# A change to a kernel

A Trainium2 kernel in raw Bass. Each change is traced through the code before it is run; then its result is given, and at the end why.

## The inputs

From the reference program:

~~~python
kernel_name = 'mk_pixart_seq_d2_seqx_r4_0e4c78'
~~~

The reference program's inputs, by name, type and shape:

~~~text
x: float32 [4, 512, 256]
cond_1024: float32 [4, 256]
ctx_1024: float32 [4, 64, 256]
mask_BxS2_bf0: bool [4, 64]
L0_xcond_ada_w: float32 [256, 1536]
L0_xcond_ada_b: float32 [1536]
L0_xcond_qkv_w: float32 [256, 768]
L0_xcond_qkv_b: float32 [768]
L0_xcond_sa_proj_w: float32 [256, 256]
L0_xcond_sa_proj_b: float32 [256]
L0_xcond_q_w: float32 [256, 256]
L0_xcond_q_b: float32 [256]
L0_xcond_kv_w: float32 [256, 512]
L0_xcond_kv_b: float32 [512]
L0_xcond_ca_proj_w: float32 [256, 256]
L0_xcond_ca_proj_b: float32 [256]
L0_xcond_fc1_w: float32 [256, 1024]
L0_xcond_fc1_b: float32 [1024]
L0_xcond_fc2_w: float32 [1024, 256]
L0_xcond_fc2_b: float32 [256]
L1_xcond_W_mod: float32 [256, 1536]
L1_xcond_b_mod: float32 [1536]
L1_xcond_W_qkv: float32 [256, 768]
L1_xcond_b_qkv: float32 [768]
L1_xcond_W_proj: float32 [256, 256]
L1_xcond_b_proj: float32 [256]
L1_xcond_W_qc: float32 [256, 256]
L1_xcond_b_qc: float32 [256]
L1_xcond_W_kvc: float32 [256, 512]
L1_xcond_b_kvc: float32 [512]
L1_xcond_W_cproj: float32 [256, 256]
L1_xcond_b_cproj: float32 [256]
L1_xcond_W_mlp1: float32 [256, 1024]
L1_xcond_b_mlp1: float32 [1024]
L1_xcond_W_mlp2: float32 [1024, 256]
L1_xcond_b_mlp2: float32 [256]
~~~

## The kernel

This version passes the check below. Parts that the changes do not touch are left out, as marked.

~~~python
from contextlib import ExitStack
import concourse.bass as bass
from concourse import mybir
ALU = mybir.AluOpType
ACT = mybir.ActivationFunctionType
AX = mybir.AxisListType
F32 = mybir.dt.float32
BF16 = mybir.dt.bfloat16
U8 = mybir.dt.uint8
P = 128
B, N, D = 4, 512, 256
H, HD = 16, 16
S = 64
DF = 4 * D
TN = N // P
KC = D // P
MC = DF // P
G = 4
NG = H // G
HC = H // KC
EPS = 1e-6
SCALE = float(HD) ** -0.5
Q_TERMS = (0, 0, 1, 1, 0, 2)
K_TERMS = (0, 1, 0, 1, 2, 0)
ROWS = HD * len(Q_TERMS)
QK_ORDER = (0, 2, 1, 3)
AT_PROJ, AT_NORM2, AT_CROSS, AT_CROSS2, AT_CMROW, AT_ATTEND = 4, 8, 24, 26, 28, 32
AT_NORM3, AT_MLP2 = 44, 52
TILES = H * TN
AT_HALF2 = AT_MLP2 + (TILES - AT_MLP2) // TN * 2
QK_AT = (4, 6, 8, 10)
MROW_LAG = 4
LAYER = [
    dict(mod_w="L0_xcond_ada_w", mod_b="L0_xcond_ada_b", qkv_w="L0_xcond_qkv_w", qkv_b="L0_xcond_qkv_b",
# ... lines 35 to 42 left out
GELU = [ACT.Gelu, ACT.Gelu_apprx_tanh]
SHIFT_A, SCALE_A, GATE_A, SHIFT_M, SCALE_M, GATE_M = range(6)
def build(nc, a, out):
    ctx = ExitStack()
    with ctx:
        def sb(name, shape, dt=F32):
            t = ctx.enter_context(nc.sbuf_tensor(name, shape, dt))
            return t[tuple(slice(None) for _ in shape)]
        def sem(name):
            return ctx.enter_context(nc.semaphore(name))
        w_qk = sb("w_qk", [P, KC, 2 * D])
        w_v = sb("w_v", [P, KC, D])
        w_p = sb("w_p", [P, KC, D])
        w_q = sb("w_q", [P, KC, D])
        w_c = sb("w_c", [P, KC, D])
        w_1 = sb("w_1", [P, KC, DF])
        w_2 = sb("w_2", [P, MC, D])
        rows = sb("rows", [P, 5, D])
        b_v, b_p, b_c, b_2, b_cv = (rows[:, i, :] for i in range(5))
# ... lines 62 to 65 left out
        col1 = columns[:, 12:12 + MC]
        cols = columns[:, 12 + MC:]
        colq = sb("colq", [P, 4])
        modc = sb("modc", [P, 12, B])
        gate = sb("gate", [P, B, 2, D])
# ... lines 71 to 75 left out
        xn_b = sb("xn_b", [P, TN, D])
        xt_b = sb("xt_b", [P, KC, N])
# ... lines 78 to 84 left out
        hid = big[:, :, :, :].rearrange("p a b n -> p (a b) n")
# ... lines 86 to 99 left out
        mv = sb("mv", [P, TN, 2])
        rstd = sb("rstd", [P, TN])
        half = sb("half", [P, TN])
        rsum = sb("rsum", [P, TN, G])
        ident = sb("ident", [P, P])
# ... lines 105 to 120 left out
        A = ctx.enter_context(nc.psum_tensor("A", [P, 4, 512], F32))
        R = ctx.enter_context(nc.psum_tensor("R", [P, 2, 512], F32))
        OA = ctx.enter_context(nc.psum_tensor("OA", [P, 512], F32))
        MI = ctx.enter_context(nc.psum_tensor("MI", [P, 512], F32))
# ... lines 125 to 139 left out
        lnv_b = sem("lnv_b")
        lnr_b = sem("lnr_b")
        ln_b = sem("ln_b")
# ... lines 143 to 152 left out
        s_max = sem("s_max")
# ... lines 154 to 166 left out
        ot_full = sem("ot_full")
        ot_ready = sem("ot_ready")
        pj_full = sem("pj_full")
        x1 = sem("x1")
        xg1 = sem("xg1")
        xtb_full = sem("xtb_full")
        xtb_ready = sem("xtb_ready")
        cq_full = sem("cq_full")
# ... lines 175 to 189 left out
        cot_full = sem("cot_full")
        cot_ready = sem("cot_ready")
        cpj_full = sem("cpj_full")
        x2 = sem("x2")
        xg2 = sem("xg2")
        xtc_full = sem("xtc_full")
        xtc_ready = sem("xtc_ready")
        h_full = sem("h_full")
        h_ready = sem("h_ready")
        mo_full = sem("mo_full")
        x3 = sem("x3")
        xg3 = sem("xg3")
# ... lines 202 to 205 left out
        LPE, LACT, LDVE, LPOOL = 8, 3, 9, 7
# ... lines 207 to 214 left out
                def ld(dst, src):
                    e.dma_start(dst, src).then_inc(ld_w, 16)
# ... lines 217 to 237 left out
            def stack_cross_keys(L):
                e.wait_ge(lp_pool, LPOOL * L + 7)
                for c in range(KC):
                    for t, k in enumerate(K_TERMS):
                        e.dma_start(ckst[HD * t:HD * (t + 1), HC * c:HC * (c + 1), :],
                                    cpart[:, k, c, 0:B * S]).then_inc(lp_dma, 16)
            def stack_self(s):
                for i, j in enumerate(QK_ORDER):
                    c, dst, terms = j % 2, (qst, kst)[j // 2], (Q_TERMS, K_TERMS)[j // 2]
                    if s:
                        e.wait_ge(st_full, 32 * (s - 1) + 16 * (c + 1))
                    e.wait_ge(parts, 4 * s + i + 1)
                    for t, k in enumerate(terms):
                        e.dma_start(dst[HD * t:HD * (t + 1), HC * c:HC * (c + 1), :],
                                    part[:, k, j, :]).then_inc(stack[c], 16)
            def max_rows(s, g):
                e.wait_ge(mrow_ready, NG * s + g + 1)
                e.dma_start(qst[ROWS:ROWS + 3, G * g:G * (g + 1), :], mrow[:, g % 2, :]).then_inc(mrd[g], 16)
            def stack_cross(s):
                e.wait_ge(cst_full, NG * s)
                for c in range(KC):
                    e.wait_ge(cparts, KC * s + c + 1)
                    for t, k in enumerate(Q_TERMS):
                        e.dma_start(cqst[HD * t:HD * (t + 1), HC * c:HC * (c + 1), :],
                                    cpart[:, k, c, :]).then_inc(cstack, 16)
            def cross_max_rows(s):
                e.wait_ge(cmrow_ready, s + 1)
                e.dma_start(cqst[ROWS + 1:ROWS + 4, :, :], cmrow[:, :]).then_inc(cmrd, 16)
            def store(s):
                e.wait_ge(x3, 2 * (s + 1))
                e.dma_start(out[s - B].rearrange("(t p) d -> p t d", p=P), x[:, s - B, :, :]).then_inc(st_out, 16)
# ... lines 269 to 292 left out
        NLD = 22 * 16
        @block.gpsimd
        def _(e):
            n = [0]
            def link(ins):
                n[0] += 1
                ins.then_inc(c_pool, 1)
                e.wait_ge(c_pool, n[0])
            def constants():
                e.memset(ident[:, :], 0.0).then_inc(c_pool, 1)
                link(e.memset(identb[:, :], 0.0))
                n[0] += 1
# ... lines 305 to 311 left out
                link(e.memset(cv[0:S, :, :, HD:2 * HD], 1.0))
                link(e.memset(cv[S:P, :, :, 3 * HD:4 * HD], 1.0))
                link(e.memset(kst[ROWS:ROWS + 3, :, :], 1.0))
                link(e.memset(cqst[ROWS:ROWS + 4, :, :], 1.0))
                e.memset(ckst[ROWS:ROWS + 4, :, :], 1.0).then_inc(consts, 1)
                e.wait_ge(consts, 1)
            def power(v, r, vs, rs, target):
                e.wait_ge(vs, target)
                link(e.tensor_scalar(r, v, EPS, 1.0, ALU.add, ALU.mult))
                e.tensor_tensor(r, r, half[:, 0:r.shape[1]], ALU.pow).then_inc(rs, 1)
            def split(f, p0, p1, p2, done):
                link(e.tensor_scalar(p0, f, 1.0, 0.0, ALU.mult, ALU.add))
                link(e.tensor_tensor(f, f, p0, ALU.subtract))
                link(e.tensor_scalar(p1, f, 1.0, 0.0, ALU.mult, ALU.add))
                e.tensor_tensor(p2, f, p1, ALU.subtract).then_inc(done, 1)
            def prepare(L):
                if L:
                    e.wait_ge(cst_full, NG * B * L)
                    pass
                base = LPOOL * L
                if L:
                    e.wait_ge(lp_dve, LDVE * L + 4)
                    link(e.tensor_scalar(rstd[:, 0:2], mv[:, 0:2, 1], EPS, 1.0, ALU.add, ALU.mult))
                    e.tensor_tensor(rstd[:, 0:2], rstd[:, 0:2], half[:, 0:2], ALU.pow).then_inc(lp_pool, 5)
                else:
                    e.memset(rstd[:, 0:2], 1.0).then_inc(lp_pool, 5)
                for c in range(KC):
                    e.wait_ge(lp_act, LACT * L + 2 + c)
                    if L == 0 and c == 0:
                        pass
                    split(ckf[:, c, :], cpart[:, 0, c, 0:B * S], cpart[:, 1, c, 0:B * S], cpart[:, 2, c, 0:B * S], lp_pool)
            def self_parts(s):
                for i, j in enumerate(QK_ORDER):
                    e.wait_ge(qk_evac, 4 * s + i + 1)
                    if i == 0 and s:
                        e.wait_ge(stack0, 192 * s)
                        e.wait_ge(stack1, 192 * s)
                    split(qf[:, i % 2, :], part[:, 0, j, :], part[:, 1, j, :], part[:, 2, j, :], parts)
            def max_parts(s, g):
                e.wait_ge(s_max, 64 * s + 16 * (g + 1))
                if g == 0:
                    e.wait_ge(mrow_full, NG * s)
                f = nmax[:, g, :, :]
                link(e.tensor_scalar(mp[:, g, :, 0, :], f, 1.0, 0.0, ALU.mult, ALU.add))
                link(e.tensor_tensor(nres[:, :, :], f, mp[:, g, :, 0, :], ALU.subtract))
                link(e.tensor_scalar(mp[:, g, :, 1, :], nres[:, :, :], 1.0, 0.0, ALU.mult, ALU.add))
                link(e.tensor_tensor(mp[:, g, :, 2, :], nres[:, :, :], mp[:, g, :, 1, :], ALU.subtract))
                e.tensor_scalar(nres[:, :, :], f, 1.0, 0.0, ALU.mult, ALU.add).then_inc(nmparts, 1)
            def add_bias(s, b_row, gate_row, ready, target, done):
                e.wait_ge(ready, target)
                b = s % B
                if gate_row is not None:
                    link(e.tensor_tensor(gbt[:, :], gate_row, b_row, ALU.mult))
                    b_row = gbt[:, :]
                e.tensor_tensor(x[:, b, :, :], x[:, b, :, :], b_row.unsqueeze(1).broadcast_to([P, TN, D]),
                                ALU.add).then_inc(done, 1)
            constants()
            for L in range(2):
                prepare(L)
                def pre(s):
                    power(mv[:, :, 1], rstd[:, :], lnv_a, lnr_a, s + 1)
                    add_bias(s, b_p, gate[:, s % B, 0, :], ln_a, s + 1, xg1)
                    self_parts(s)
                pre(B * L)
                for g in range(NG):
                    max_parts(B * L, g)
                for s in range(B * L, B * L + B):
                    more = s % B < B - 1
                    if more:
                        pre(s + 1)
                    power(mv[:, :, 1], rstd[:, :], lnv_b, lnr_b, 2 * s + 1)
                    add_bias(s, b_c, None, ln_b, 2 * s + 1, xg2)
                    if more:
                        max_parts(s + 1, 0)
                        max_parts(s + 1, 1)
                    power(mv[:, :, 1], rstd[:, :], lnv_b, lnr_b, 2 * s + 2)
                    add_bias(s, b_2, gate[:, s % B, 1, :], ln_b, 2 * s + 2, xg3)
                    if more:
                        max_parts(s + 1, 2)
                        max_parts(s + 1, 3)
        @block.vector
        def _(e):
            n = [0]
            def link(ins):
                n[0] += 1
                ins.then_inc(c_dve, 1)
                e.wait_ge(c_dve, n[0])
            def statistics(src, vs):
                for t in range(TN):
                    ins = e.bn_stats(stat[:, t, :], src[:, t, :])
                link(ins)
                for t in range(TN):
                    ins = e.bn_aggr(mv[:, t, :], stat[:, t, :])
                ins.then_inc(vs, 1)
            def normalise(src, dst, vs, rs, done, k):
                e.wait_ge(vs, k)
                e.wait_ge(rs, k)
                for t in range(TN):
                    ins = e.tensor_scalar(dst[:, t, :], src[:, t, :], mv[:, t, 0:1], rstd[:, t:t + 1],
                                          ALU.subtract, ALU.mult)
                ins.then_inc(done, 1)
            def prepare(L):
                base = LDVE * L
                n_ = LAYER[L]
# ... lines 416 to 422 left out
                else:
                    e.wait_ge(h_ready, MC * B * L)
                    link(e.memset(ckst[ROWS:ROWS + 1, :, :], 0.0))
                def permute(dst, src):
                    return e.tensor_copy(dst.rearrange("p (j d h) -> p j d h", d=HD, h=HC),
                                         src.rearrange("p (j h d) -> p j d h", d=HD, h=HC))
# ... lines 429 to 435 left out
                if L == 0:
                    link(e.tensor_copy(csT[:, :, :], MI[:, 0:KC * B].rearrange("p (k b) -> p k b", k=KC)))
                    link(e.tensor_copy(csb[:, :, :, :], csT[:, :, :].unsqueeze(3).broadcast_to([P, KC, B, P])))
                e.tensor_copy(columns[:, :], MI[:, 256:256 + 20 + MC]).then_inc(lp_dve, 1)
                e.wait_ge(lp_dve, base + 1)
                link(e.tensor_scalar(colq[:, 0:2], cols[:, 0:2], SCALE, None, ALU.mult))
                e.tensor_scalar(colq[:, 2:4], cols[:, 4:6], SCALE, None, ALU.mult).then_inc(lp_dve, 1)
                e.wait_ge(lp_pe, LPE * L + 2)
                e.tensor_tensor(modc[:, :, :], MI[:, 0:12 * B].rearrange("p (j b) -> p j b", j=12),
# ... lines 445 to 481 left out
            def modulate(full, k, ready, dst, scale, shift, b, src):
                for c in range(KC):
                    e.wait_ge(full, k + c + 1)
                    e.tensor_scalar(dst[:, c, :], src[:, c, :], modc[:, 2 * scale + c, b:b + 1],
                                    modc[:, 2 * shift + c, b:b + 1], ALU.mult, ALU.add).then_inc(ready, 1)
            def pre(s):
                b = s % B
                if s == 0:
                    e.wait_ge(ld_x, 16)
                elif s >= B:
                    e.wait_ge(x3, 2 * (s - B + 1))
                e.wait_ge(xta_full, KC * s)
                statistics(x[:, b, :, :], lnv_a)
                normalise(x[:, b, :, :], xn_a, lnv_a, lnr_a, ln_a, s + 1)
                e.wait_ge(v_full, 2 * s)
                modulate(xta_full, KC * s, xta_ready, xt_a, SCALE_A, SHIFT_A, b, R)
            def values(s):
                e.wait_ge(av_done, 16 * s)
                for i in range(2):
                    e.wait_ge(v_full, 2 * s + i + 1)
                    e.tensor_tensor(vaug[:, 2 * i:2 * i + 2, :, 0:HD],
                                    R[:, i, :].rearrange("p (t h d) -> p t h d", t=2, h=H),
                                    b_v.rearrange("p (h d) -> p h d", h=H).unsqueeze(1).broadcast_to([P, 2, H, HD]),
                                    ALU.add).then_inc(v_ready, 1)
            def maxes(s, m0, m1):
                if s is None:
                    return
                if m0 == 0:
                    e.wait_ge(nmparts, NG * s)
                for m in range(m0, m1):
                    h, t = m // TN, m % TN
                    e.wait_ge(s_full, TILES * s + m + 1)
                    e.tensor_reduce(nmax[:, h // G, t, h % G:h % G + 1], R[:, m % 2, :], AX.X, ALU.max,
                                    negate=True).then_inc(s_max, 1)
            def unnormalised(s, g):
                e.wait_ge(av_done, 16 * s + 4 * (g + 1))
                if g >= 2:
                    e.wait_ge(ut_full, NG * s + g - 1)
                elif s:
                    e.wait_ge(cut_full, NG * s)
                e.tensor_copy(u[:, g % 2, :], OA[:, :]).then_inc(u_ready, 1)
            def out_norm(k, g, ut, on):
                e.wait_ge(ut, k + 1)
                m = MI[:, :].rearrange("p (t j d) -> p t j d", t=TN, j=G)
                link(e.reciprocal(rsum[:, :, :], m[:, :, :, HD]))
                dst = xn_b[:, :, HD * G * g:HD * G * (g + 1)].rearrange("p t (j d) -> p t j d", j=G)
                e.tensor_tensor(dst, m[:, :, :, 0:HD], rsum[:, :, :].unsqueeze(3).broadcast_to([P, TN, G, HD]),
                                ALU.mult).then_inc(on, 1)
            def residual(s, full, xg, xs, gate_row, banks, halves=(0, 1)):
                b = s % B
                e.wait_ge(xg, s + 1)
                for i in halves:
                    e.wait_ge(full, 2 * s + i + 1)
                    y = banks[:, i, :].rearrange("p (t n) -> p t n", t=2)
                    if gate_row is not None:
                        e.wait_ge(xs, 2 * s + i)
                        link(e.tensor_tensor(tmp[:, :, :], y, gate_row.unsqueeze(1).broadcast_to([P, 2, D]), ALU.mult))
                        y = tmp[:, :, :]
                    e.tensor_tensor(x[:, b, 2 * i:2 * i + 2, :], y, x[:, b, 2 * i:2 * i + 2, :], ALU.add).then_inc(xs, 1)
            def split(f, p0, p1, p2, done):
                link(e.tensor_copy(p0, f))
                link(e.tensor_tensor(f, f, p0, ALU.subtract))
                link(e.tensor_copy(p1, f))
                e.tensor_tensor(p2, f, p1, ALU.subtract).then_inc(done, 1)
            def cross_parts(s):
                e.wait_ge(cstack, 192 * s)
                e.wait_ge(lp_dma, 192 * (s // B + 1))
                for c in range(KC):
                    e.wait_ge(cq_evac, KC * s + c + 1)
                    split(qf[:, c, :], cpart[:, 0, c, :], cpart[:, 1, c, :], cpart[:, 2, c, :], cparts)
            def cross_max(s, t0):
                e.wait_ge(cmrow_full, s)
                for t in (t0, t0 + 1):
                    e.wait_ge(cs_full, TN * s + t + 1)
                    i = 2 * (t % 2)
                    e.tensor_reduce(cnmax[:, t, :], A[:, i:i + 2, :].rearrange("p i (h n) -> p (i h) n", n=S),
                                    AX.X, ALU.max, negate=True).then_inc(cs_max, 1)
            def cross_max_parts(s):
                e.wait_ge(cs_max, TN * (s + 1))
                f = cnmax[:, :, :]
                link(e.tensor_copy(cmp_[:, :, 0, :], f))
                link(e.tensor_tensor(cnres[:, :, :], f, cmp_[:, :, 0, :], ALU.subtract))
                link(e.tensor_copy(cmp_[:, :, 1, :], cnres[:, :, :]))
                e.tensor_tensor(cmp_[:, :, 2, :], cnres[:, :, :], cmp_[:, :, 1, :], ALU.subtract).then_inc(cnmparts, 1)
            for L in range(2):
# ... lines 567 to 570 left out
                for s in range(B * L, B * L + B):
                    b = s % B
                    nxt = s + 1 if b < B - 1 else None
                    if nxt is not None:
                        pre(nxt)
                    e.wait_ge(xtc_full, KC * s)
                    for g in range(NG):
                        unnormalised(s, g)
                        out_norm(NG * s + g, g, ut_full, on_ready)
                    maxes(nxt, 0, AT_PROJ)
                    residual(s, pj_full, xg1, x1, gate[:, b, 0, :], A[:, 2:4, :])
                    e.wait_ge(x1, 2 * (s + 1))
                    e.wait_ge(ot_full, KC * (s + 1))
                    statistics(x[:, b, :, :], lnv_b)
                    maxes(nxt, AT_PROJ, AT_NORM2)
                    normalise(x[:, b, :, :], xn_b, lnv_b, lnr_b, ln_b, 2 * s + 1)
                    cross_parts(s)
                    if nxt is not None:
                        values(nxt)
                    maxes(nxt, AT_NORM2, AT_CROSS)
                    cross_max(s, 0)
                    maxes(nxt, AT_CROSS, AT_CROSS2)
                    cross_max(s, 2)
                    cross_max_parts(s)
                    maxes(nxt, AT_CROSS2, AT_ATTEND)
                    e.wait_ge(xtb_full, KC * (s + 1))
                    for g in range(NG):
                        maxes(nxt, AT_ATTEND + 2 * g, AT_ATTEND + 2 * g + 2)
                        out_norm(NG * s + g, g, cut_full, con_ready)
                    residual(s, cpj_full, xg2, x2, None, A[:, 2:4, :])
                    e.wait_ge(x2, 2 * (s + 1))
                    e.wait_ge(cot_full, KC * (s + 1))
                    statistics(x[:, b, :, :], lnv_b)
                    maxes(nxt, AT_ATTEND + 2 * NG, AT_NORM3)
                    normalise(x[:, b, :, :], xn_b, lnv_b, lnr_b, ln_b, 2 * s + 2)
                    e.wait_ge(cpj_full, 2 * (s + 1))
                    modulate(xtc_full, KC * s, xtc_ready, xt_b, SCALE_M, SHIFT_M, b, A)
                    maxes(nxt, AT_NORM3, AT_HALF2)
                    residual(s, mo_full, xg3, x3, gate[:, b, 1, :], A[:, 0:2, :], (0,))
                    maxes(nxt, AT_HALF2, TILES)
                    residual(s, mo_full, xg3, x3, gate[:, b, 1, :], A[:, 0:2, :], (1,))
        @block.scalar
        def _(e):
            def prepare(L):
                if L == 0:
                    e.wait_ge(ld_c, 32)
                    e.activation(cs[:, :], cond[:, :], ACT.Silu).then_inc(lp_act, 1)
                else:
                    e.activation(colq[0:1, 3:4], colq[0:1, 3:4], ACT.Copy) if False else None
                for c in range(KC):
                    e.wait_ge(lp_pe, LPE * L + 7 + c)
                    if c == 0 and L == 0:
                        e.wait_ge(ld_w, NLD)
                    e.activation(ckf[:, c, :], R[:, c, 0:B * S], ACT.Identity, bias=cols[:, 6 + c:7 + c]).then_inc(lp_act, 1 if L == 0 or c == 0 else 2)
            def qk(s, i):
                j = QK_ORDER[i]
                if i == 0:
                    e.wait_ge(lp_dve, LDVE * (s // B) + 2)
                    e.wait_ge(cparts, KC * (s if s % B == 0 else s - 1))
                e.wait_ge(qk_full, 4 * s + i + 1)
                if i >= 2:
                    e.wait_ge(parts, 4 * s + i - 1)
                if j < 2:
                    ins = e.activation(qf[:, i % 2, :], R[:, i % 2, :], ACT.Identity, bias=colq[:, j:j + 1], scale=SCALE)
                else:
                    ins = e.activation(qf[:, i % 2, :], R[:, i % 2, :], ACT.Identity, bias=cols[:, j:j + 1])
                ins.then_inc(qk_evac, 1)
            def row(s, g):
                if s is None:
                    return
                k = NG * s + g
                e.wait_ge(mrow_full, k + 1)
                if k >= 2:
                    e.wait_ge(mrd[(k - 2) % NG], 16 * ((k - 2) // NG + 1))
                e.copy(mrow[:, g % 2, :], R[0:3 * G, 0, :]).then_inc(mrow_ready, 1)
            def exps(s, n):
                if n == 0:
                    e.wait_ge(mo_full, 2 * s)
                    if s % B == 0:
                        e.wait_ge(lp_pe, LPE * (s // B + 1))
                for m in (2 * n, 2 * n + 1):
                    e.wait_ge(st_full, 32 * s + m + 1)
                    if m >= 4:
                        e.wait_ge(av_done, 16 * s + (m - 4) // 2 + 1)
                    e.activation(big[:, m % 4, :, :], A[:, 2 - 2 * (m % 2):4 - 2 * (m % 2), :], ACT.Exp).then_inc(exp_done, 1)
            def copies(full, k, dst, ready, src, free, fk):
                e.wait_ge(free, fk)
                for c in range(KC):
                    e.wait_ge(full, k + c + 1)
                    e.copy(dst[:, c, :], src[:, c, :]).then_inc(ready, 1)
            def cross_q(s, nxt):
                e.wait_ge(parts, 4 * (s + 1 if nxt is None else nxt + 1))
                for c in range(KC):
                    e.wait_ge(cq_full, KC * s + c + 1)
                    e.activation(qf[:, c, :], A[:, 2 + c, :], ACT.Identity, bias=colq[:, 2 + c:3 + c],
                                 scale=SCALE).then_inc(cq_evac, 1)
            def cross(s, nxt):
                e.wait_ge(cmrow_full, s + 1)
                e.wait_ge(cmrd, 16 * s)
                e.copy(cmrow[:, :], MI[0:3 * H, :]).then_inc(cmrow_ready, 1)
                e.wait_ge(av_done, 16 * (s + 1))
                e.wait_ge(ut_full, NG * (s + 1))
                for g in range(NG + 1):
                    if g < NG:
                        e.wait_ge(cst_full, NG * s + g + 1)
                        i = 2 * (g % 2)
                        e.activation(big[:, g, :, :], A[:, i:i + 2, :], ACT.Exp).then_inc(cexp_done, 1)
                    if g:
                        e.wait_ge(cav_done, NG * s + g)
                        if g > 2:
                            e.wait_ge(cut_full, NG * s + g - 2)
                        e.copy(u[:, (g - 1) % 2, :], OA[:, :]).then_inc(cu_ready, 1)
                    if 2 * (g - 1) == 32 + MROW_LAG - AT_ATTEND:
                        row(nxt, 1)
            def gelu(s):
                e.wait_ge(cav_done, NG * (s + 1))
                for m in range(MC):
                    e.wait_ge(h_full, MC * s + m + 1)
                    e.activation(hid[:, m, :], A[:, m % 4, :], GELU[s // B], bias=col1[:, m:m + 1]).then_inc(h_ready, 1)
            for L in range(2):
                prepare(L)
                for i in range(4):
                    qk(B * L, i)
                for g in range(NG - 1):
                    row(B * L, g)
                for s in range(B * L, B * L + B):
                    nxt = s + 1 if s % B < B - 1 else None
                    for n in range(16):
                        exps(s, n)
                        if n == 1:
                            row(s, NG - 1)
                        if nxt is not None and n in QK_AT:
                            qk(nxt, QK_AT.index(n))
                    copies(ot_full, KC * s, xt_b, ot_ready, A, h_full, MC * s)
                    copies(xtb_full, KC * s, xt_b, xtb_ready, A, pj_full, 2 * (s + 1))
                    cross_q(s, nxt)
                    row(nxt, 0)
                    cross(s, nxt)
                    copies(cot_full, KC * s, xt_b, cot_ready, A, cq_full, KC * (s + 1))
                    gelu(s)
                    row(nxt, 2)
        @block.tensor
        def _(e):
            def mm(o, l, r, start=True, stop=True):
                return e.matmul(o, l, r, start=start, stop=stop, skip_group_check=True)
            def prepare(L):
                if L == 0:
                    e.wait_ge(lp_act, 1)
                    e.wait_ge(consts, 1)
                    for k in range(KC):
                        ins = e.transpose(MI[:, k * B:(k + 1) * B], cs[:, k * P:(k + 1) * P], ident[0:B, 0:B])
                else:
                    e.wait_ge(con_ready, NG * B * L)
                    e.wait_ge(c_dve, 0)
                e.wait_ge(ld_w, NLD * (L + 1))
                e.transpose(MI[:, 256:256 + 12 + MC], colr[:, :], ident[0:12 + MC, 0:12 + MC])
                e.wait_ge(lp_cols, L + 1)
                e.transpose(MI[:, 268 + MC:276 + MC], colpp[:, :], ident[0:8, 0:8]).then_inc(lp_pe, 1)
                e.wait_ge(lp_dve, LDVE * L + 1)
                for j in range(12):
                    for k in range(KC):
                        ins = mm(MI[:, j * B:(j + 1) * B], w_mod[:, k, j * P:(j + 1) * P], csT[:, k, :],
                                 k == 0, k == KC - 1)
                ins.then_inc(lp_pe, 1)
                for b in range(B):
                    for i, m in enumerate((GATE_A, GATE_M)):
                        for k in range(KC):
                            ins = mm(A[:, b, i * D:(i + 1) * D], csb[:, k, b, :], w_mod[:, k, m * D:(m + 1) * D],
                                     k == 0, k == KC - 1)
                ins.then_inc(lp_pe, 1)
                e.wait_ge(lp_dve, LDVE * L + 5)
                for k in range(KC):
                    for i in range(2):
                        ins = e.transpose(R[:, k, i * P:(i + 1) * P], cxn[:, i, k * P:(k + 1) * P], ident[:, :])
                ins.then_inc(lp_pe, 1)
                e.wait_ge(lp_dve, LDVE * L + 6)
                for b in range(B):
                    for o in (0, S):
                        for k in range(KC):
                            ins = mm(A[o:o + S, b, 0:D], cxT[:, k, b * S:(b + 1) * S], w_kv[:, k, D:2 * D],
                                     k == 0, k == KC - 1)
                    if b % 2:
                        ins.then_inc(lp_pe, 1)
                for c in range(KC):
                    for k in range(KC):
                        ins = mm(R[:, c, 0:B * S], w_ck[:, k, c * P:(c + 1) * P], cxT[:, k, :],
                                 k == 0, k == KC - 1)
                    ins.then_inc(lp_pe, 1)
            def transposes(src, dst, full):
                for c in range(KC):
                    for t in range(TN):
                        ins = e.transpose(dst[:, c, t * P:(t + 1) * P], src[:, t, c * P:(c + 1) * P], ident[:, :])
                    ins.then_inc(full, 1)
            def rows_out(src, w, dst, full, kc):
                for i in range(2):
                    for t in (2 * i, 2 * i + 1):
                        for k in range(kc):
                            ins = mm(dst[:, i, (t % 2) * D:(t % 2 + 1) * D], src[:, k, t * P:(t + 1) * P], w[:, k, :],
                                     k == 0, k == kc - 1)
                    ins.then_inc(full, 1)
            def norm_rows(s):
                e.wait_ge(ln_a, s + 1)
                e.wait_ge(s_max, TILES * s)
                e.wait_ge(mrow_ready, NG * s)
                if s % B == 0:
                    e.wait_ge(lp_act, LACT * (s // B + 1))
                transposes(xn_a, R, xta_full)
            def qk(s, i):
                e.wait_ge(xta_ready, KC * (s + 1))
                if i >= 2:
                    e.wait_ge(qk_evac, 4 * s + i - 1)
                for k in range(KC):
                    ins = mm(R[:, i % 2, :], w_qk[:, k, QK_ORDER[i] * P:(QK_ORDER[i] + 1) * P], xt_a[:, k, :],
                             k == 0, k == KC - 1)
                ins.then_inc(qk_full, 1)
            def values(s):
                e.wait_ge(qk_evac, 4 * (s + 1))
                if s % B:
                    e.wait_ge(s_max, TILES * s + AT_NORM2)
                rows_out(xt_a, w_v, R, v_full, KC)
            def scores_rows(s, m0, m1):
                if s is None:
                    return
                if m0 == 0:
                    e.wait_ge(qk_evac, 4 * (s + 1))
                if m0 == (AT_NORM2 if s % B else 0):
                    e.wait_ge(v_ready, 2 * (s + 1))
                for m in range(m0, m1):
                    h, t = m // TN, m % TN
                    if m % (TILES // KC) == 0:
                        e.wait_ge(stack[h // HC], 192 * (s + 1))
                    if m >= 2:
                        e.wait_ge(s_max, TILES * s + m - 1)
                    if m % 16 == MROW_LAG and m > 16:
                        max_row(s, m // 16 - 1)
                        e.wait_ge(mrow_ready, NG * s + m // 16)
                    mm(R[:, m % 2, :], qst[0:ROWS, h, t * P:(t + 1) * P], kst[0:ROWS, h, :]).then_inc(s_full, 1)
            def max_row(s, g):
                if g == NG - 1:
                    e.wait_ge(s_max, TILES * (s + 1))
                e.wait_ge(nmparts, NG * s + g + 1)
                for t in range(TN):
                    ins = mm(R[0:3 * G, 0, t * P:(t + 1) * P], mp[:, g, t, :, :].rearrange("p a b -> p (a b)"), identb[:, :])
                ins.then_inc(mrow_full, 1)
            def un_transpose(k, g, ur, ut, free):
                e.wait_ge(ur, k + 1)
                for f, v in free:
                    e.wait_ge(f, v)
                for t in range(TN):
                    ins = e.transpose(MI[:, t * P:(t + 1) * P], u[:, g % 2, t * P:(t + 1) * P], ident[:, :])
                ins.then_inc(ut, 1)
            def attend(s, nxt):
                def st(g, kc):
                    for i in range(2):
                        m = 32 * s + 2 * (4 * g + kc) + i
                        if m % 32 >= 2:
                            e.wait_ge(exp_done, m - 1)
                        elif m % 32 == 1:
                            e.wait_ge(x3, 2 * s)
                        for j in (2 * i, 2 * i + 1):
                            h = G * g + j
                            ins = mm(A[:, (j + 2) % 4, :], kst[0:ROWS + 3, h, kc * P:(kc + 1) * P], qst[0:ROWS + 3, h, :])
                        ins.then_inc(st_full, 1)
                def av(g, kc):
                    e.wait_ge(exp_done, 32 * s + 2 * (4 * g + kc) + 2)
                    if kc == 0:
                        if g:
                            e.wait_ge(u_ready, NG * s + g)
                        else:
                            e.wait_ge(cu_ready, NG * s)
                    for j in range(G):
                        ins = mm(OA[32 * j:32 * j + 32, :], vaug[:, kc, G * g + j, :], big[:, 2 * (kc % 2) + j // 2, j % 2, :],
                                 kc == 0, kc == TN - 1)
                    ins.then_inc(av_done, 1)
# ... lines 845 to 862 left out
                        last = (g, kc)
                av(*last)
                un_transpose(NG * s + NG - 1, NG - 1, u_ready, ut_full, [(on_ready, NG * s + NG - 1)])
            def post_self(s, nxt):
                e.wait_ge(on_ready, NG * (s + 1))
                e.wait_ge(exp_done, 32 * (s + 1))
                transposes(xn_b, A, ot_full)
                scores_rows(nxt, 0, AT_PROJ)
                e.wait_ge(ot_ready, KC * (s + 1))
                rows_out(xt_b, w_p, A[:, 2:4, :], pj_full, KC)
            def cross(s, nxt):
                b = s % B
                scores_rows(nxt, AT_PROJ, AT_NORM2)
                e.wait_ge(ln_b, 2 * s + 1)
                transposes(xn_b, A, xtb_full)
                e.wait_ge(xtb_ready, KC * (s + 1))
                e.wait_ge(x1, 2 * (s + 1))
                for c in range(KC):
                    for k in range(KC):
                        ins = mm(A[:, 2 + c, :], w_q[:, k, c * P:(c + 1) * P], xt_b[:, k, :], k == 0, k == KC - 1)
                    ins.then_inc(cq_full, 1)
                if nxt is not None:
                    values(nxt)
                scores_rows(nxt, AT_NORM2, AT_CROSS)
                e.wait_ge(cstack, 192 * (s + 1))
                e.wait_ge(cq_evac, KC * (s + 1))
                e.wait_ge(lp_dma, 192 * (s // B + 1))
                for t in range(TN):
                    if t == 2:
                        scores_rows(nxt, AT_CROSS, AT_CROSS2)
# ... lines 893 to 907 left out
                def st(g):
                    if g >= 2:
                        e.wait_ge(cexp_done, NG * s + g - 1)
                    for j in range(G):
                        o = S * (j % 2)
                        ins = mm(A[o:o + S, 2 * (g % 2) + j // 2, :], ckst[:, G * g + j, b * S:(b + 1) * S], cqst[:, G * g + j, :])
                    ins.then_inc(cst_full, 1)
                def av(g):
                    e.wait_ge(cexp_done, NG * s + g + 1)
                    if g:
                        e.wait_ge(cu_ready, NG * s + g)
                    else:
                        e.wait_ge(u_ready, NG * (s + 1))
                    for i in range(2):
                        ins = mm(OA[S * i:S * (i + 1), :], cv[:, b, 2 * g + i, :], big[:, g, i, :])
                    ins.then_inc(cav_done, 1)
# ... lines 924 to 927 left out
                    av(g)
                    scores_rows(nxt, AT_ATTEND + 2 * g, AT_ATTEND + 2 * g + 2)
                    un_transpose(NG * s + g, g, cu_ready, cut_full,
                                 [(con_ready, NG * s + g)] if g else [(cmrow_ready, s + 1)])
                e.wait_ge(con_ready, NG * (s + 1))
                e.wait_ge(cexp_done, NG * (s + 1))
                transposes(xn_b, A, cot_full)
                e.wait_ge(cot_ready, KC * (s + 1))
                rows_out(xt_b, w_c, A[:, 2:4, :], cpj_full, KC)
                scores_rows(nxt, AT_ATTEND + 2 * NG, AT_NORM3)
            def mlp(s, nxt):
                e.wait_ge(ln_b, 2 * s + 2)
                transposes(xn_b, A, xtc_full)
                e.wait_ge(xtc_ready, KC * (s + 1))
                e.wait_ge(x2, 2 * (s + 1))
                for m in range(MC):
                    if m >= 4:
                        e.wait_ge(h_ready, MC * s + m - 3)
                    for k in range(KC):
                        ins = mm(A[:, m % 4, :], w_1[:, k, m * P:(m + 1) * P], xt_b[:, k, :], k == 0, k == KC - 1)
                    ins.then_inc(h_full, 1)
                    scores_rows(nxt, AT_NORM3 + m, AT_NORM3 + m + 1)
                e.wait_ge(h_ready, MC * (s + 1))
                for t in range(TN):
                    for k in range(MC):
                        ins = mm(A[:, t // 2, (t % 2) * D:(t % 2 + 1) * D], hid[:, k, t * P:(t + 1) * P], w_2[:, k, :],
                                 k == 0, k == MC - 1)
                    if t % 2:
                        ins.then_inc(mo_full, 1)
                    m = AT_MLP2 + (TILES - AT_MLP2) // TN * t
                    scores_rows(nxt, m, m + (TILES - AT_MLP2) // TN)
# ... lines 959 to 971 left out
_INS = ["x", "cond_1024", "ctx_1024", "mask_BxS2_bf0"] + [n for layer in LAYER for n in layer.values()]
def kernel(**inputs):
# ... lines 974 to 979 left out
    for name in _INS:
        v = _np.ascontiguousarray(inputs[name])
        arrays[f"in_{name}_dram"] = v
        args[name] = nc.dram_tensor(f"in_{name}_dram", v.shape, _mybir.dt.from_np(v.dtype), kind="ExternalInput").ap()
    o = nc.dram_tensor("out_0_dram", (B, N, D), _mybir.dt.float32, kind="ExternalOutput").ap()
# ... lines 985 to 988 left out
~~~

## The check

Each version is built for the chip and then run in the instruction-level simulator with its race detector on. The run must end, and the outputs must be finite and agree with the reference within bounds. A version can fail by a data race, a semaphore race, a deadlock, NaN or inf, wrong values, a read of memory that it has not written, or a refusal by the build. The simulator fills memory that was never written with NaN and refuses most reads of bytes that still belong to an earlier tile.

## Change 1, to the kernel above

~~~diff
--- before.py
+++ after.py
@@ -25,7 +25,7 @@
 ROWS = HD * len(Q_TERMS)
 QK_ORDER = (0, 2, 1, 3)
 AT_PROJ, AT_NORM2, AT_CROSS, AT_CROSS2, AT_CMROW, AT_ATTEND = 4, 8, 24, 26, 28, 32
-AT_NORM3, AT_MLP2 = 44, 52
+AT_HALFQ, AT_NORM3, AT_HALFM, AT_MLP2 = 10, 42, 44, 52
 TILES = H * TN
 AT_HALF2 = AT_MLP2 + (TILES - AT_MLP2) // TN * 2
 QK_AT = (4, 6, 8, 10)
@@ -315,6 +315,10 @@
                 link(e.memset(cqst[ROWS:ROWS + 4, :, :], 1.0))
                 e.memset(ckst[ROWS:ROWS + 4, :, :], 1.0).then_inc(consts, 1)
                 e.wait_ge(consts, 1)
+            def power_halves(k):
+                for i in range(2):
+                    ts = slice(2 * i, 2 * i + 2)
+                    power(mv[:, ts, 1], rstd[:, ts], lnv_b, lnr_b, k + i + 1)
             def power(v, r, vs, rs, target):
                 e.wait_ge(vs, target)
                 link(e.tensor_scalar(r, v, EPS, 1.0, ALU.add, ALU.mult))
@@ -379,13 +383,13 @@
                     more = s % B < B - 1
                     if more:
                         pre(s + 1)
-                    power(mv[:, :, 1], rstd[:, :], lnv_b, lnr_b, 2 * s + 1)
-                    add_bias(s, b_c, None, ln_b, 2 * s + 1, xg2)
+                    power_halves(4 * s)
+                    add_bias(s, b_c, None, ln_b, 4 * s + 2, xg2)
                     if more:
                         max_parts(s + 1, 0)
                         max_parts(s + 1, 1)
-                    power(mv[:, :, 1], rstd[:, :], lnv_b, lnr_b, 2 * s + 2)
-                    add_bias(s, b_2, gate[:, s % B, 1, :], ln_b, 2 * s + 2, xg3)
+                    power_halves(4 * s + 2)
+                    add_bias(s, b_2, gate[:, s % B, 1, :], ln_b, 4 * s + 4, xg3)
                     if more:
                         max_parts(s + 1, 2)
                         max_parts(s + 1, 3)
@@ -396,17 +400,17 @@
                 n[0] += 1
                 ins.then_inc(c_dve, 1)
                 e.wait_ge(c_dve, n[0])
-            def statistics(src, vs):
-                for t in range(TN):
+            def statistics(src, vs, ts=range(TN)):
+                for t in ts:
                     ins = e.bn_stats(stat[:, t, :], src[:, t, :])
                 link(ins)
-                for t in range(TN):
+                for t in ts:
                     ins = e.bn_aggr(mv[:, t, :], stat[:, t, :])
                 ins.then_inc(vs, 1)
-            def normalise(src, dst, vs, rs, done, k):
+            def normalise(src, dst, vs, rs, done, k, ts=range(TN)):
                 e.wait_ge(vs, k)
                 e.wait_ge(rs, k)
-                for t in range(TN):
+                for t in ts:
                     ins = e.tensor_scalar(dst[:, t, :], src[:, t, :], mv[:, t, 0:1], rstd[:, t:t + 1],
                                           ALU.subtract, ALU.mult)
                 ins.then_inc(done, 1)
@@ -578,33 +582,40 @@
                         unnormalised(s, g)
                         out_norm(NG * s + g, g, ut_full, on_ready)
                     maxes(nxt, 0, AT_PROJ)
-                    residual(s, pj_full, xg1, x1, gate[:, b, 0, :], A[:, 2:4, :])
+                    residual(s, pj_full, xg1, x1, gate[:, b, 0, :], A[:, 2:4, :], (0,))
+                    e.wait_ge(x1, 2 * s + 1)
+                    statistics(x[:, b, :, :], lnv_b, (0, 1))
+                    residual(s, pj_full, xg1, x1, gate[:, b, 0, :], A[:, 2:4, :], (1,))
+                    e.wait_ge(ot_full, 2 * (s + 1))
+                    normalise(x[:, b, :, :], xn_b, lnv_b, lnr_b, ln_b, 4 * s + 1, (0, 1))
                     e.wait_ge(x1, 2 * (s + 1))
-                    e.wait_ge(ot_full, KC * (s + 1))
-                    statistics(x[:, b, :, :], lnv_b)
+                    statistics(x[:, b, :, :], lnv_b, (2, 3))
                     maxes(nxt, AT_PROJ, AT_NORM2)
-                    normalise(x[:, b, :, :], xn_b, lnv_b, lnr_b, ln_b, 2 * s + 1)
+                    normalise(x[:, b, :, :], xn_b, lnv_b, lnr_b, ln_b, 4 * s + 2, (2, 3))
+                    maxes(nxt, AT_NORM2, AT_HALFQ)
                     cross_parts(s)
                     if nxt is not None:
                         values(nxt)
-                    maxes(nxt, AT_NORM2, AT_CROSS)
+                    maxes(nxt, AT_HALFQ, AT_CROSS)
                     cross_max(s, 0)
                     maxes(nxt, AT_CROSS, AT_CROSS2)
                     cross_max(s, 2)
                     cross_max_parts(s)
                     maxes(nxt, AT_CROSS2, AT_ATTEND)
-                    e.wait_ge(xtb_full, KC * (s + 1))
+                    e.wait_ge(xtb_full, 2 * (s + 1))
                     for g in range(NG):
                         maxes(nxt, AT_ATTEND + 2 * g, AT_ATTEND + 2 * g + 2)
                         out_norm(NG * s + g, g, cut_full, con_ready)
-                    residual(s, cpj_full, xg2, x2, None, A[:, 2:4, :])
+                    residual(s, cpj_full, xg2, x2, None, A[:, 2:4, :], (0,))
+                    e.wait_ge(x2, 2 * s + 1)
+                    statistics(x[:, b, :, :], lnv_b, (0, 1))
+                    residual(s, cpj_full, xg2, x2, None, A[:, 2:4, :], (1,))
+                    e.wait_ge(cot_full, 2 * (s + 1))
+                    normalise(x[:, b, :, :], xn_b, lnv_b, lnr_b, ln_b, 4 * s + 3, (0, 1))
                     e.wait_ge(x2, 2 * (s + 1))
-                    e.wait_ge(cot_full, KC * (s + 1))
-                    statistics(x[:, b, :, :], lnv_b)
+                    statistics(x[:, b, :, :], lnv_b, (2, 3))
                     maxes(nxt, AT_ATTEND + 2 * NG, AT_NORM3)
-                    normalise(x[:, b, :, :], xn_b, lnv_b, lnr_b, ln_b, 2 * s + 2)
-                    e.wait_ge(cpj_full, 2 * (s + 1))
-                    modulate(xtc_full, KC * s, xtc_ready, xt_b, SCALE_M, SHIFT_M, b, A)
+                    normalise(x[:, b, :, :], xn_b, lnv_b, lnr_b, ln_b, 4 * s + 4, (2, 3))
                     maxes(nxt, AT_NORM3, AT_HALF2)
                     residual(s, mo_full, xg3, x3, gate[:, b, 1, :], A[:, 0:2, :], (0,))
                     maxes(nxt, AT_HALF2, TILES)
@@ -653,11 +664,22 @@
                     if m >= 4:
                         e.wait_ge(av_done, 16 * s + (m - 4) // 2 + 1)
                     e.activation(big[:, m % 4, :, :], A[:, 2 - 2 * (m % 2):4 - 2 * (m % 2), :], ACT.Exp).then_inc(exp_done, 1)
-            def copies(full, k, dst, ready, src, free, fk):
+            def copies(full, k, ready, free, fk):
                 e.wait_ge(free, fk)
-                for c in range(KC):
-                    e.wait_ge(full, k + c + 1)
-                    e.copy(dst[:, c, :], src[:, c, :]).then_inc(ready, 1)
+                for i in range(2):
+                    h = slice(i * N // 2, (i + 1) * N // 2)
+                    e.wait_ge(full, k + i + 1)
+                    e.copy(xt_b[:, :, h], A[:, i, :].rearrange("p (c n) -> p c n", c=KC)).then_inc(ready, 1)
+            def modulated(s):
+                e.wait_ge(cpj_full, 2 * (s + 1))
+                for i in range(2):
+                    h = slice(i * N // 2, (i + 1) * N // 2)
+                    e.wait_ge(xtc_full, 2 * s + i + 1)
+                    for c in range(KC):
+                        ins = e.activation(xt_b[:, c, h], A[:, i, c * N // 2:(c + 1) * N // 2], ACT.Identity,
+                                           bias=modc[:, 2 * SHIFT_M + c, s % B:s % B + 1],
+                                           scale=modc[:, 2 * SCALE_M + c, s % B:s % B + 1])
+                    ins.then_inc(xtc_ready, 1)
             def cross_q(s, nxt):
                 e.wait_ge(parts, 4 * (s + 1 if nxt is None else nxt + 1))
                 for c in range(KC):
@@ -686,7 +708,7 @@
                 e.wait_ge(cav_done, NG * (s + 1))
                 for m in range(MC):
                     e.wait_ge(h_full, MC * s + m + 1)
-                    e.activation(hid[:, m, :], A[:, m % 4, :], GELU[s // B], bias=col1[:, m:m + 1]).then_inc(h_ready, 1)
+                    e.activation(hid[:, m, :], A[:, (m + 2) % 4, :], GELU[s // B], bias=col1[:, m:m + 1]).then_inc(h_ready, 1)
             for L in range(2):
                 prepare(L)
                 for i in range(4):
@@ -701,12 +723,13 @@
                             row(s, NG - 1)
                         if nxt is not None and n in QK_AT:
                             qk(nxt, QK_AT.index(n))
-                    copies(ot_full, KC * s, xt_b, ot_ready, A, h_full, MC * s)
-                    copies(xtb_full, KC * s, xt_b, xtb_ready, A, pj_full, 2 * (s + 1))
+                    copies(ot_full, 2 * s, ot_ready, h_full, MC * s)
+                    copies(xtb_full, 2 * s, xtb_ready, pj_full, 2 * (s + 1))
                     cross_q(s, nxt)
                     row(nxt, 0)
                     cross(s, nxt)
-                    copies(cot_full, KC * s, xt_b, cot_ready, A, cq_full, KC * (s + 1))
+                    copies(cot_full, 2 * s, cot_ready, cq_full, KC * (s + 1))
+                    modulated(s)
                     gelu(s)
                     row(nxt, 2)
         @block.tensor
@@ -761,8 +784,16 @@
                     for t in range(TN):
                         ins = e.transpose(dst[:, c, t * P:(t + 1) * P], src[:, t, c * P:(c + 1) * P], ident[:, :])
                     ins.then_inc(full, 1)
-            def rows_out(src, w, dst, full, kc):
+            def transpose_half(src, i, full):
+                for c in range(KC):
+                    for t in (2 * i, 2 * i + 1):
+                        o = c * N // 2 + (t % 2) * P
+                        ins = e.transpose(A[:, i, o:o + P], src[:, t, c * P:(c + 1) * P], ident[:, :])
+                ins.then_inc(full, 1)
+            def rows_out(src, w, dst, full, kc, ready=None, target=0):
                 for i in range(2):
+                    if ready is not None:
+                        e.wait_ge(ready, target + i + 1)
                     for t in (2 * i, 2 * i + 1):
                         for k in range(kc):
                             ins = mm(dst[:, i, (t % 2) * D:(t % 2 + 1) * D], src[:, k, t * P:(t + 1) * P], w[:, k, :],
@@ -786,14 +817,14 @@
             def values(s):
                 e.wait_ge(qk_evac, 4 * (s + 1))
                 if s % B:
-                    e.wait_ge(s_max, TILES * s + AT_NORM2)
+                    e.wait_ge(s_max, TILES * s + AT_HALFQ)
                 rows_out(xt_a, w_v, R, v_full, KC)
             def scores_rows(s, m0, m1):
                 if s is None:
                     return
                 if m0 == 0:
                     e.wait_ge(qk_evac, 4 * (s + 1))
-                if m0 == (AT_NORM2 if s % B else 0):
+                if m0 == (AT_HALFQ if s % B else 0):
                     e.wait_ge(v_ready, 2 * (s + 1))
                 for m in range(m0, m1):
                     h, t = m // TN, m % TN
@@ -866,24 +897,29 @@
             def post_self(s, nxt):
                 e.wait_ge(on_ready, NG * (s + 1))
                 e.wait_ge(exp_done, 32 * (s + 1))
-                transposes(xn_b, A, ot_full)
+                for i in range(2):
+                    transpose_half(xn_b, i, ot_full)
                 scores_rows(nxt, 0, AT_PROJ)
-                e.wait_ge(ot_ready, KC * (s + 1))
-                rows_out(xt_b, w_p, A[:, 2:4, :], pj_full, KC)
+                rows_out(xt_b, w_p, A[:, 2:4, :], pj_full, KC, ot_ready, 2 * s)
             def cross(s, nxt):
                 b = s % B
                 scores_rows(nxt, AT_PROJ, AT_NORM2)
-                e.wait_ge(ln_b, 2 * s + 1)
-                transposes(xn_b, A, xtb_full)
-                e.wait_ge(xtb_ready, KC * (s + 1))
-                e.wait_ge(x1, 2 * (s + 1))
-                for c in range(KC):
-                    for k in range(KC):
-                        ins = mm(A[:, 2 + c, :], w_q[:, k, c * P:(c + 1) * P], xt_b[:, k, :], k == 0, k == KC - 1)
-                    ins.then_inc(cq_full, 1)
+                for i in range(2):
+                    e.wait_ge(ln_b, 4 * s + i + 1)
+                    transpose_half(xn_b, i, xtb_full)
+                    if i == 0:
+                        scores_rows(nxt, AT_NORM2, AT_HALFQ)
+                    e.wait_ge(xtb_ready, 2 * s + i + 1)
+                    e.wait_ge(x1, 2 * (s + 1))
+                    h = slice(i * N // 2, (i + 1) * N // 2)
+                    for c in range(KC):
+                        for k in range(KC):
+                            ins = mm(A[:, 2 + c, h], w_q[:, k, c * P:(c + 1) * P], xt_b[:, k, h], k == 0, k == KC - 1)
+                        if i:
+                            ins.then_inc(cq_full, 1)
                 if nxt is not None:
                     values(nxt)
-                scores_rows(nxt, AT_NORM2, AT_CROSS)
+                scores_rows(nxt, AT_HALFQ, AT_CROSS)
                 e.wait_ge(cstack, 192 * (s + 1))
                 e.wait_ge(cq_evac, KC * (s + 1))
                 e.wait_ge(lp_dma, 192 * (s // B + 1))
@@ -931,22 +967,34 @@
                                  [(con_ready, NG * s + g)] if g else [(cmrow_ready, s + 1)])
                 e.wait_ge(con_ready, NG * (s + 1))
                 e.wait_ge(cexp_done, NG * (s + 1))
-                transposes(xn_b, A, cot_full)
-                e.wait_ge(cot_ready, KC * (s + 1))
-                rows_out(xt_b, w_c, A[:, 2:4, :], cpj_full, KC)
+                for i in range(2):
+                    transpose_half(xn_b, i, cot_full)
+                rows_out(xt_b, w_c, A[:, 2:4, :], cpj_full, KC, cot_ready, 2 * s)
                 scores_rows(nxt, AT_ATTEND + 2 * NG, AT_NORM3)
             def mlp(s, nxt):
-                e.wait_ge(ln_b, 2 * s + 2)
-                transposes(xn_b, A, xtc_full)
-                e.wait_ge(xtc_ready, KC * (s + 1))
-                e.wait_ge(x2, 2 * (s + 1))
-                for m in range(MC):
-                    if m >= 4:
+                for i in range(2):
+                    e.wait_ge(ln_b, 4 * s + i + 3)
+                    transpose_half(xn_b, i, xtc_full)
+                    if i == 0:
+                        scores_rows(nxt, AT_NORM3, AT_HALFM)
+                    e.wait_ge(xtc_ready, 2 * s + i + 1)
+                    e.wait_ge(x2, 2 * (s + 1))
+                    h = slice(i * N // 2, (i + 1) * N // 2)
+                    for m in range(3):
+                        for k in range(KC):
+                            ins = mm(A[:, (m + 2) % 4, h], w_1[:, k, m * P:(m + 1) * P], xt_b[:, k, h],
+                                     k == 0, k == KC - 1)
+                        if i:
+                            ins.then_inc(h_full, 1)
+                for m in range(3, MC):
+                    if m > 3:
                         e.wait_ge(h_ready, MC * s + m - 3)
                     for k in range(KC):
-                        ins = mm(A[:, m % 4, :], w_1[:, k, m * P:(m + 1) * P], xt_b[:, k, :], k == 0, k == KC - 1)
+                        ins = mm(A[:, (m + 2) % 4, :], w_1[:, k, m * P:(m + 1) * P], xt_b[:, k, :], k == 0, k == KC - 1)
                     ins.then_inc(h_full, 1)
-                    scores_rows(nxt, AT_NORM3 + m, AT_NORM3 + m + 1)
+                    if m > 3:
+                        m_ = AT_HALFM + (AT_MLP2 - AT_HALFM) // 4 * (m - 4)
+                        scores_rows(nxt, m_, m_ + (AT_MLP2 - AT_HALFM) // 4)
                 e.wait_ge(h_ready, MC * (s + 1))
                 for t in range(TN):
                     for k in range(MC):
~~~

### Trace

1. Hunks in order.
 - Constants: AT_HALFQ=10, AT_NORM3 44→42, AT_HALFM=44, AT_MLP2=52.
 - Pool: `power_halves` on `mv`/`rstd` columns 0:2 and 2:4. Targets for lnv_b/lnr_b/ln_b go from 2 to 4 per sample.
 - Vector: `statistics` and `normalise` take `ts`; residuals are split; `maxes` points move; `modulate` of xt_b leaves this engine.
 - Scalar: `copies` works per token half from bank i of A. New `modulated` reads modc and A and increments xtc_ready. `gelu` reads bank (m+2)%4.
 - Tensor: `transpose_half` writes A[:, i]. `rows_out` waits per half. The q projection and the first three MLP columns run in halves. Score slots move.

2. Layout of `transpose_half`. For i=1, c=1, t=3: o = 256+128 = 384, bank 1. The copy views bank 1 as (c n) with n=256, so c=1, n=128:256 lands in xt_b[:, 1, 384:512], which is token tile 3. `rows_out` reads `src[:, k, t * P:(t + 1) * P]`, tile 3 at 384. For i=0, c=0, t=0 the offset is 0 everywhere. `modulated` reads A[:, i, 256c:256c+256] into xt_b[:, c, h]; the shapes are [P,256] on both sides. Layout agrees.

3. Semaphore totals. lnv_b, lnr_b and ln_b each rise four times per sample. For s=0 the targets are 1,2 then 3,4; for s=3, 13..16; for s=7, 29..32. Pool uses `k + i + 1` with k=4s and 4s+2, so it matches. add_bias waits ln_b 4s+2 and 4s+4, after both halves. ot_full, xtb_full, cot_full and xtc_full get one increment per half, 2 per sample, so unchanged waits such as `e.wait_ge(xtc_full, KC * s)` keep their meaning. cq_full fires only at i=1, once per c: still 2. h_full: three at i=1, then m=3..7: 8.

4. Does half statistics read x or mv too early? Residual (0,) increments x1 to 2s+1, awaited before bn_stats on tiles 0,1. bn_stats is linked before bn_aggr. `normalise` for (0, 1) waits lnv_b and lnr_b 4s+1. Statistics of (2, 3) follows a wait for x1 2s+2. Pool writes rstd[:, 2:4] only after lnv_b 4s+2, which comes behind `pre(nxt)`'s reads on a strict FIFO Vector queue. `half[:, 0:r.shape[1]]` becomes width 2, filled. Pool adds b_c to x only after ln_b 4s+2, so after both normalisations have read it. Nothing overlaps.

5. xn_b reuse. normalise (0,1) comes after `e.wait_ge(ot_full, 2 * (s + 1))`; the later one follows cot_full 2(s+1). Cross out_norm follows xtb_full 2(s+1). The next sample's out_norm follows xtc_full 2s at its own s, i.e. all transposes of the previous one. The removed modulate's xtc_full waits are therefore not missed there.

6. xt_b reuse. ot copies wait h_full 8s (previous w_1 products finished). xtb copies wait pj_full 2(s+1), cot copies cq_full 2(s+1), modulated waits cpj_full 2(s+1). Apart from the ot copies of a layer's first sample, each names the last matmul reader of both halves. In the q loop, half 0 is read by Tensor before Scalar writes half 1, which is at other columns.

7. PSUM banks around attention projection. Transposes use banks 0 and 1, output 2 and 3. Scalar may copy bank 0 while Tensor writes bank 1. Residual (0,) reads bank 2 while Tensor fills bank 3. The xtb transpose into bank 0 follows the ot_ready 2s+2 wait inside rows_out. The q products into banks 2,3 follow x1 2(s+1). Half 1 of bank 2 starts a group after half 0's has closed with k==1, so clearing the written bits on that bank costs nothing; the Trainium skill says the clear touches bits, not data. cross_q reads bank 2 only after c=0 at i=1.

8. PSUM banks in the MLP. m=0,1,2 go to banks 2,3,0; m=3 to bank 1. Bank 0 holds the transposed half 0: is it still being read? `e.wait_ge(xtc_ready, 2 * s + i + 1)` comes first, so modulated has read it. The i=1 transpose goes to bank 1, distinct. m=3 has no h_ready wait, but xtc_ready 2s+2 was awaited, so bank 1 is free. m=4 to bank 2 waits h_ready 8s+1, gelu m=0 on bank 2; m=7 to bank 1 waits 8s+4, gelu m=3 on bank 1. Gelu m=0 can read bank 2 while Tensor writes 3, 0, 1 only. w_2 output into banks 0,1 waits all eight. Banks 2,3 first used: x2 2(s+1) awaited. The next attend's printed st m=0 uses banks 2,3, whose gelu readers have finished; m=1 waits x3.

9. modc moved to Scalar: written before read? Vector writes it in prepare between lp_dve steps 2 and 4; Tensor awaits lp_dve +5 later and Scalar's xtc_full descends from Tensor and from ln_b. Rewriting for L=1: Vector waits h_ready 32, and Scalar increments that in gelu behind modulated on its FIFO. Activation computes func(scale*in+bias) with [P,1] pointers, same formula as mult then add. PSUM reads and SBUF writes are legal for Scalar.

10. Deadlock, first half. Tensor: scores 4..7, ln_b 4s+1, transpose, scores 8,9. m=4 needs s_max 3, m=5 needs 4; Vector has passed maxes(0,4). m=6 needs 5, which comes from maxes(4,8), placed after normalise (0,1) and statistics (2,3). Those need only pj_full, ot_full and Pool's lnr_b, none of which depends on scores 6,7. Pool gets there after pre(s+1), whose inputs are from attend. Then m=8,9 need s_max 7,8, given by maxes(4,8). Vector's normalise (2,3) waits Pool 4s+2, then maxes(8,10), giving 10, which `values` awaits. cross_parts needs cq_evac, and Tensor reaches i=1 by ln_b 4s+2 alone with Scalar's copies. `scores_rows(nxt, 10, 24)` begins with v_ready, supplied by Vector's values. No cycle.

11. R banks: scores 8,9 run before values; values waits s_max 64s+10, so both reduced. m0 == 10 waits v_ready, so R has been evacuated.

12. Deadlock, second half. Scores 40,41 need s_max 39,40, from the g-loop maxes. ln_b 4s+3 needs Pool, which first does max_parts 0 and 1, needing s_max 32: reached. Scores 42,43 need s_max 41,42, from maxes(40,42), placed before normalise 4s+4. Afterwards m=4..7 give m_=44,46,48,50, up to 52; Vector's maxes(42,58) covers these. At m=52 max_row 2 needs nmparts (Pool after ln_b 4s+4 and s_max 48) and mrow_ready from Scalar's row(nxt, 2) for the later wait, behind gelu whose h_full are all issued. Scalar's modulated waits only on cpj_full and xtc_full. With nxt None scores vanish and the rest still progresses.

13. Parts of attend, cross and prepare are left out, including any further wait on the renumbered semaphores; printed lines show none stale.

14. The riskiest new access is m=2's product into bank 0 beside the Scalar read of the transposed half, closed by the xtc_ready 2s+i+1 wait. No fault found; the forecast is that the version passes.

Verdict before the run: it passes the check (chance of passing: 88 in 100).

### Result

The version passed the check.

## Why change 1 passed

A near version failed with a data race:

~~~text
PsumBankConflict: PSUM bank conflict (core 0): Activation READ(A) and the earlier PE WRITE(A) both use PSUM bank 0, partitions 0-31, and nothing orders them: the earlier instruction is PE instruction #338 and engine Activation is only synchronized with PE instructions through #336.
Prior Instruction I-6078 :  PE Matmult out=[dt.float32@A_set+384:[[2048, 128], [1, 128]]] in=[dt.float32@ident_set:[[128, 128], [1, 128]], dt.float32@xn_b_set+768:[[1024, 128], [1, 128]]] start_tensor_calc=True stop_tensor_calc=True is_transpose=True tile_size=(128, 128) tile_position=(0, 0) 
[cut]
~~~

From that version to this one (the hunks that bear on the fault; 2 others are left out):

~~~diff
--- before.py
+++ after.py
@@ -670,5 +670,5 @@
                     h = slice(i * N // 2, (i + 1) * N // 2)
                     e.wait_ge(full, k + i + 1)
-                    e.copy(xt_b[:, :, h], A[:, 0:KC, h]).then_inc(ready, 1)
+                    e.copy(xt_b[:, :, h], A[:, i, :].rearrange("p (c n) -> p c n", c=KC)).then_inc(ready, 1)
             def modulated(s):
                 e.wait_ge(cpj_full, 2 * (s + 1))
@@ -788,5 +788,6 @@
                 for c in range(KC):
                     for t in (2 * i, 2 * i + 1):
-                        ins = e.transpose(A[:, c, t * P:(t + 1) * P], src[:, t, c * P:(c + 1) * P], ident[:, :])
+                        o = c * N // 2 + (t % 2) * P
+                        ins = e.transpose(A[:, i, o:o + P], src[:, t, c * P:(c + 1) * P], ident[:, :])
                 ins.then_inc(full, 1)
             def rows_out(src, w, dst, full, kc, ready=None, target=0):
@@ -980,5 +981,5 @@
                     e.wait_ge(x2, 2 * (s + 1))
                     h = slice(i * N // 2, (i + 1) * N // 2)
-                    for m in range(4):
+                    for m in range(3):
                         for k in range(KC):
                             ins = mm(A[:, (m + 2) % 4, h], w_1[:, k, m * P:(m + 1) * P], xt_b[:, k, h],
~~~

The easiest place to break is `post_self`, where `transpose_half(xn_b, i, ot_full)` runs for i=0 and i=1 with no wait between them. The loop for `cot_full` has the same form. Once half 0 is signalled, Scalar may copy it while Tensor transposes half 1. The version is safe because each half has its own bank: Tensor writes `A[:, i, o:o + P]`, and Scalar copies from `A[:, i, :]`. Half 0 uses bank 0 and half 1 uses bank 1.

The near version wrote `A[:, c, t * P:(t + 1) * P]` and read `A[:, 0:KC, h]`, so both halves touched banks 0 and 1. The message's PE output at A+384 with input xn_b+768 is c=0, t=3, the second transpose of half 1 (#338). Activation was synchronized only through #336, likely the last transpose of half 0, which carries the increment. The message does not name the Scalar instruction; it is likely the i=0 copy. The columns differ, but the bank and quadrant are shared. The Trainium skill's PSUM page makes that a collision, so disjoint columns do not help.

The new layout also needs `for m in range(3)`: a half-0 product for m=3 would sit in bank 1, where the half-1 transpose then lands (not run). The product for m=2 goes to bank 0 after the wait on `xtc_ready`.

On a chip. No chip run of this version is shown, and a pass in the simulator leaves that open.

The trace in hindsight. Step 7 decided it: "Scalar may copy bank 0 while Tensor writes bank 1" is exactly what the near version lacked. Step 2 proved the layout, and step 8 the MLP banks.

Step 10 is false where it says "Those need only pj_full, ot_full and Pool's lnr_b". The path through the second residual and the two later calls also waits on `xg1`, `x1` and `lnv_b`. `xg1` was already met by the first residual, and the other two are Vector's own, so no cycle follows.

Step 9's "between lp_dve steps 2 and 4" rested on left-out lines of prepare. The pass settles that doubt, and step 13's about unseen waits, for the simulator only.

To carry over. When a PSUM handoff is split into halves so that one engine reads the first while Tensor writes the second, check that the halves lie in different banks or quadrants, since disjoint columns of one bank and quadrant still collide; then check which later products share the bank of the second half.
